# A change to a kernel

A Trainium2 kernel in Tile for eight cores. Each change is traced through the code before it is run; then its result is given, and at the end why.

## The inputs

From the reference program:

~~~python
kernel_name = 'mk_macaron_d1_jaxref_r8_6e2d94'
~~~

The reference program's inputs, by name, type and shape, before any split over the cores:

~~~text
L0_attn_x: bfloat16 [1, 2048, 128]
L0_attn_norm1_w: bfloat16 [128]
L0_attn_norm1_b: bfloat16 [128]
L0_attn_norm2_w: bfloat16 [128]
L0_attn_norm2_b: bfloat16 [128]
L0_attn_wq: bfloat16 [128, 128]
L0_attn_wk: bfloat16 [128, 128]
L0_attn_wv: bfloat16 [128, 128]
L0_attn_wo: bfloat16 [128, 128]
L0_attn_w1: bfloat16 [512, 128]
L0_attn_b1: bfloat16 [512]
L0_attn_w2: bfloat16 [128, 512]
L0_attn_b2: bfloat16 [128]
L0_attn_ls1: bfloat16 [128]
L0_attn_ls2: bfloat16 [128]
L0_ffn_Wr: bfloat16 [128, 8]
L0_ffn_Wu: bfloat16 [7, 128, 512]
L0_ffn_Wg: bfloat16 [7, 128, 512]
L0_ffn_Wd: bfloat16 [7, 512, 128]
L0_ffn_Wu_s: bfloat16 [128, 512]
L0_ffn_Wg_s: bfloat16 [128, 512]
L0_ffn_Wd_s: bfloat16 [512, 128]
~~~

## The kernel

This version passes the check below. Lines that stand in the diff are not repeated here, as marked.

~~~python
import numpy as np
import concourse.bass as bass
import concourse.tile as tile
from concourse import mybir
from concourse.kernels.custom_comms.mesh import tile_mesh_allgather_device
F = mybir.dt.float32
B = mybir.dt.bfloat16
H = mybir.dt.float16
I32 = mybir.dt.int32
ACT = mybir.ActivationFunctionType
OP = mybir.AluOpType
AX = mybir.AxisListType
EPS = 1e-5
WINDOW = 125
def input_shard_spec():
    return {}
def _consts():
    import ml_dtypes
    i = np.arange(128)
    ident = np.eye(128)
    ustrict = (i[:, None] < i[None, :]).astype(np.float64)
    rm = np.zeros((128, 128))
    for e in range(128):
        j = e % 8
        if j < 4:
            rm[e + 4, e] = -1.0
        else:
            rm[e - 4, e] = 1.0
# ... lines 29 to 38 stand in the diff
        t = np.arange(384) + c * 256 - 128
        f = t[None, :] * inv[i % 4][:, None]
# ... lines 41 to 56 stand in the diff
        nc.vector.bn_stats(st[:, b, :], src[:, b, :])
    for b in range(nb):
# ... lines 59 to 115 stand in the diff
    xg = pp.tile([128, 2, 512], F, name="xg", tag="a")
    xs = dp.tile([128, ns], B, name="xs" + sfx)
    n0 = min(7, 512 // cap)
    parts = [(0, 0, n0 * cap)] + ([(1, n0 * cap, ns)] if n0 < 7 else [])
    for pi, lo, hi in parts:
# ... lines 121 to 185 stand in the diff
    mv = dp.tile([128, 3, 2], F, name="mva")
    for b in range(3):
        nc.vector.bn_stats(st[:, b, :], x1[:, b, :])
    for b in range(3):
        nc.vector.bn_aggr(mv[:, b, :], st[:, b, :])
    ln1 = dp.tile([128, 3], F, name="ln1")
# ... lines 192 to 253 stand in the diff
            for i in range(2):
# ... lines 255 to 310 stand in the diff
    out = outs[0]
# ... lines 312 to 321 stand in the diff
        class PP:
            def tile(self, shape, dt, name, tag):
                return pp0.tile(shape, dt, name=name, tag=tag, bufs=2 if tag == "a" else 4)
        k.pp = pp = PP()
# ... lines 326 to 392 stand in the diff
        nc.vector.tensor_tensor(k.Wr_c[:], Wr[:], wm[:], OP.subtract)
        k.Wr_hi = wp.tile([128, 8], B, name="Wr_hi")
        nc.vector.tensor_copy(k.Wr_hi[:], k.Wr_c[:])
# ... lines 396 to 401 stand in the diff
        nc.vector.tensor_copy(k.vec[:], vp_[:])
        k.wkT = wp.tile([128, 256], B, name="wkT")
# ... lines 404 to 410 stand in the diff
        k.wvT = wp.tile([128, 128], B, name="wvT")
        k.woT = wp.tile([128, 128], B, name="woT")
        for s_, dst in ((wsm["wv"], k.wvT), (wos, k.woT)):
            t = pp.tile([128, 128], B, name="wtp2", tag="b")
            nc.tensor.transpose(t[:], s_[:], k.ident)
            nc.scalar.copy(dst[:], t[:])
        w2x = wp.tile([128, 512], B, name="w2x")
# ... lines 418 to 438 stand in the diff
~~~

## The check

Each version is built for the chip and then run in the instruction-level simulator with its race detector on. The run must end, and the outputs must be finite and agree with the reference within bounds. A version can fail by a data race, a semaphore race, a deadlock, NaN or inf, wrong values, a read of memory that it has not written, or a refusal by the build. The simulator fills memory that was never written with NaN and refuses most reads of bytes that still belong to an earlier tile. Tile gives a tile its slot at its first write; tiles of one tag take their slots in the order in which the code first writes them, while other ready work may be reordered; a deadlock over slots is found when the kernel is built. The race detector takes semaphore waits and drains, with what follows from them, as order. Queue order serves between TensorE's matmuls and transposes, except in the row-tile case below; on another engine it does not order a compute instruction's write after an earlier compute instruction's read, whatever the distance. It also counts as data races, when nothing orders them, two engines on one PSUM bank and 32-partition quadrant, reads included; two matmuls from different row tiles of one tiling mode into one bank and quadrant; and two Pool instructions in which different Q7 cores both read or both write the same 16 partitions, the cores being counted from each operand's start partition. A wait on an engine's compute instruction covers its earlier compute instructions. Most reads of SBUF or PSUM bytes last written under another tensor's name are refused, padding included.

## Change 1, to the kernel above

~~~diff
--- before.py
+++ after.py
@@ -29,10 +29,14 @@
     own = ((i[None, :] - i[:, None] >= 0) & (i[None, :] - i[:, None] < WINDOW)).astype(np.float64)
     prev = ((i[None, :] + 128 - i[:, None]) < WINDOW).astype(np.float64)
     qm = ((i[:, None] % 32) // 8 == np.arange(4)[None, :]).astype(np.float64)
-    cb = np.concatenate([ident, rm, ustrict, own, prev, np.ones((128, 128))], 1).astype(ml_dtypes.bfloat16)
+    hsel = (i[:, None] // 8 == np.arange(16)[None, :]).astype(np.float64)
+    selb = np.zeros((128, 16, 128))
+    for h in range(16):
+        selb[h, h, :] = 1.0
+    cb = np.concatenate([ident, ustrict, rm, own, prev, hsel], 1).astype(ml_dtypes.bfloat16)
+    cs = selb[0:16].reshape(16, 2048).astype(ml_dtypes.bfloat16)
     wt = np.tile((8 - np.arange(8))[None, :], (128, 1))
-    cf = np.concatenate([i[:, None], qm, wt, ident], 1).astype(np.float32)
-    ch = np.concatenate([np.tile(np.arange(672)[None, :], (128, 1)), ident], 1).astype(np.float16)
+    cf = np.concatenate([i[:, None], qm, wt], 1).astype(np.float32)
     inv = 1.0 / 10000.0 ** (np.arange(0, 8, 2) / 8.0)
     tab = np.zeros((8, 128, 896), np.float64)
     for c in range(8):
@@ -41,16 +45,24 @@
         tab[c, :, 0:384] = np.cos(f)
         tab[c, :, 384:768] = np.sin(f)
         tab[c, :, 768:896] = prev * (1.0 if c > 0 else 0.0)
-    return cb, cf, ch, tab.astype(np.float16)
+    return cb, cf, cs, tab.astype(np.float16)
 def bcast(ap, shape):
     return ap.broadcast_to(shape)
 class K:
     pass
-def moe(k, src, nb, cap, router_fp32):
+def after(tc, inst, *prevs):
+    for p in prevs:
+        if p is not None:
+            tc.add_manual_dep(inst.ins, p.ins.name, mybir.DependencyInfo(mybir.DependencyClass.NoSync, mybir.DependencyReason.DATA), reason="issue order")
+    return inst
+def moe(k, src, nb, cap, last):
     nc, tc, wp, pp, dp = k.nc, k.tc, k.wp, k.pp, k.dp
     T = nb * 128
     ns = 7 * cap
-    sfx = "1" if router_fp32 is False else "2"
+    sfx = "_m2" if last else "_m1"
+    per = 128 // cap
+    rows = per * cap
+    ng = (7 + per - 1) // per
     st = dp.tile([128, nb, 6], F, name="st" + sfx)
     mv = dp.tile([128, nb, 2], F, name="mv" + sfx)
     for b in range(nb):
@@ -59,57 +71,56 @@
         nc.vector.bn_aggr(mv[:, b, :], st[:, b, :])
     lnv = dp.tile([128, nb], F, name="lnv" + sfx)
     r = dp.tile([128, nb], F, name="r" + sfx)
-    nc.scalar.activation(lnv[:], mv[:, :, 1], ACT.Ln, bias=k.eps[:, 0:1])
-    nc.scalar.activation(r[:], lnv[:], ACT.Exp, scale=-0.5)
-    nc.scalar.preload_act_table(ACT.Silu)
-    if router_fp32:
+    i0 = nc.scalar.activation(lnv[:], mv[:, :, 1], ACT.Ln, bias=k.eps[:, 0:1])
+    after(tc, i0, k.tbl)
+    i1 = nc.scalar.activation(r[:], lnv[:], ACT.Exp, scale=-0.5)
+    k.tbl = after(tc, nc.scalar.preload_act_table(ACT.Silu), i1)
+    L = pp.tile([128, nb, 8], F, name="L", tag="b")
+    if last:
         tp = pp.tile([128, T], F, name="tpf", tag="b")
+        xT = dp.tile([128, T], F, name="xTf")
         for b in range(nb):
             nc.tensor.transpose(tp[:, b * 128:(b + 1) * 128], src[:, b, :], k.ident_f[:])
-        xT = dp.tile([128, T], F, name="xTf")
         nc.vector.tensor_copy(xT[:], tp[:])
-        L = pp.tile([128, nb, 8], F, name="L", tag="b")
         for b in range(nb):
             nc.tensor.matmul(L[:, b, :], lhsT=xT[:, b * 128:(b + 1) * 128], rhs=k.Wr_c[:], start=True, stop=True)
     else:
         tp = pp.tile([128, T], B, name="tpb", tag="b")
-        for b in range(nb):
-            nc.tensor.transpose(tp[:, b * 128:(b + 1) * 128], src[:, b, :], k.ident[:])
         xT = dp.tile([128, T], B, name="xTb")
+        for b in range(nb):
+            nc.tensor.transpose(tp[:, b * 128:(b + 1) * 128], src[:, b, :], k.ident)
         nc.vector.tensor_copy(xT[:], tp[:])
-        L = pp.tile([128, nb, 8], F, name="L", tag="b")
         for b in range(nb):
             nc.tensor.matmul(L[:, b, :], lhsT=xT[:, b * 128:(b + 1) * 128], rhs=k.Wr_hi[:], start=True, stop=False)
             nc.tensor.matmul(L[:, b, :], lhsT=xT[:, b * 128:(b + 1) * 128], rhs=k.Wr_lo[:], start=False, stop=True)
     m = dp.tile([128, nb], F, name="m" + sfx)
+    mb = m[:].unsqueeze(2).broadcast_to([128, nb, 8])
     nc.vector.reduce_max(m[:], L[:], axis=AX.X)
     eq = dp.tile([128, nb, 8], F, name="eq" + sfx)
-    nc.vector.tensor_tensor(eq[:], L[:], bcast(m[:].unsqueeze(2), [128, nb, 8]), OP.is_ge)
-    wt = bcast(k.wt[:].unsqueeze(1), [128, nb, 8])
+    nc.vector.tensor_tensor(eq[:], L[:], mb, OP.is_ge)
+    wt = k.wt.unsqueeze(1).broadcast_to([128, nb, 8])
     nc.vector.tensor_tensor(eq[:], eq[:], wt, OP.mult)
     m2 = dp.tile([128, nb], F, name="m2" + sfx)
     nc.vector.reduce_max(m2[:], eq[:], axis=AX.X)
     oh = dp.tile([128, nb, 8], B, name="oh" + sfx)
-    nc.vector.tensor_tensor(oh[:], wt, bcast(m2[:].unsqueeze(2), [128, nb, 8]), OP.is_equal)
+    nc.vector.tensor_tensor(oh[:], wt, m2[:].unsqueeze(2).broadcast_to([128, nb, 8]), OP.is_equal)
     R = pp.tile([128, nb, 8], F, name="R", tag="b")
-    nc.tensor.matmul(R[:], lhsT=k.ustrict[:], rhs=oh[:], start=True, stop=False)
+    nc.tensor.matmul(R[:], lhsT=k.ones[0:1, :], rhs=k.base[cap][0:1, 0:nb, :], start=True, stop=False)
+    nc.tensor.matmul(R[:], lhsT=k.ustrict, rhs=oh[:], start=False, stop=(nb == 1))
     for d in range(1, nb):
-        nc.tensor.matmul(R[:, d:, :], lhsT=k.ones[:], rhs=oh[:, 0:nb - d, :], start=False, stop=False)
-    nc.tensor.matmul(R[:], lhsT=k.ones[0:1, :], rhs=k.base[cap][0:1, 0:nb, :], start=False, stop=True)
+        nc.tensor.matmul(R[:, d:, :], lhsT=k.ones[:], rhs=oh[:, 0:nb - d, :], start=False, stop=(d == nb - 1))
     sl = dp.tile([128, nb, 8], F, name="sl" + sfx)
     nc.vector.tensor_tensor(sl[:], oh[:], R[:], OP.mult)
     slot = dp.tile([128, nb], F, name="slot" + sfx)
     nc.vector.tensor_reduce(slot[:], sl[:], axis=AX.X, op=OP.add)
-    slot_h = dp.tile([128, nb], H, name="sloth" + sfx)
-    nc.vector.tensor_copy(slot_h[:], slot[:])
     z = dp.tile([128, nb, 128], B, name="z" + sfx)
     for b in range(nb):
         nc.vector.tensor_scalar(z[:, b, :], src[:, b, :], mv[:, b, 0:1], r[:, b:b + 1], OP.subtract, OP.mult)
     zp = pp.tile([128, T], B, name="zp", tag="b")
     for b in range(nb):
-        nc.tensor.transpose(zp[:, b * 128:(b + 1) * 128], z[:, b, :], k.ident[:])
+        nc.tensor.transpose(zp[:, b * 128:(b + 1) * 128], z[:, b, :], k.ident)
     zT = dp.tile([128, T], B, name="zT" + sfx)
-    nc.scalar.copy(zT[:], zp[:])
+    after(tc, nc.scalar.copy(zT[:], zp[:]), k.tbl)
     P = dp.tile([128, nb, ns], B, name="P" + sfx)
     for b in range(nb):
         nc.vector.tensor_scalar(P[:, b, :], k.iota_h[:, 0:ns], slot[:, b:b + 1], None, OP.is_equal)
@@ -121,65 +132,90 @@
         for b in range(nb):
             nc.tensor.matmul(xg[:, pi, 0:hi - lo], lhsT=z[:, b, :], rhs=P[:, b, lo:hi], start=(b == 0), stop=(b == nb - 1))
     for pi, lo, hi in parts:
-        nc.vector.tensor_copy(xs[:, lo:hi], xg[:, pi, 0:hi - lo])
+        after(tc, nc.scalar.copy(xs[:, lo:hi], xg[:, pi, 0:hi - lo]), k.tbl)
+    acc = pp.tile([128, nb, 128], F, name="acc", tag="b")
+    opened = [False]
+    def add(out_, lhsT, rhs, stop=False):
+        nc.tensor.matmul(out_, lhsT=lhsT, rhs=rhs, start=not opened[0], stop=stop, skip_group_check=True)
+        opened[0] = True
     hs = dp.tile([128, 4, T], B, name="hs" + sfx)
     for c in range(4):
         a = pp.tile([128, 2, 512], F, name="a", tag="a")
+        nc.tensor.matmul(a[:, 1, 0:T], lhsT=k.Wg_s[:, c::4], rhs=zT[:], start=True, stop=True)
         nc.tensor.matmul(a[:, 0, 0:T], lhsT=k.Wu_s[:, c::4], rhs=zT[:], start=True, stop=True)
-        nc.tensor.matmul(a[:, 1, 0:T], lhsT=k.Wg_s[:, c::4], rhs=zT[:], start=True, stop=True)
         s = dp.tile([128, T], B, name="s_sh" + sfx, tag="s" + sfx, bufs=3)
-        nc.scalar.activation(s[:], a[:, 1, 0:T], ACT.Silu)
+        after(tc, nc.scalar.activation(s[:], a[:, 1, 0:T], ACT.Silu), k.tbl)
         nc.vector.scalar_tensor_tensor(hs[:, c, :], s[:], 0.5, a[:, 0, 0:T], OP.mult, OP.mult)
-    sh = pp.tile([128, nb, 128], F, name="sh", tag="b")
+    tok = (lambda b: slice(b, None, 2)) if last else (lambda b: slice(b * 128, (b + 1) * 128))
     for b in range(nb):
         for c in range(4):
-            nc.tensor.matmul(sh[:, b, :], lhsT=hs[:, c, b * 128:(b + 1) * 128], rhs=k.Wd_s[:, c, :], start=(c == 0), stop=(c == 3))
-    xsh = dp.tile([128, nb, 128], F, name="xsh" + sfx)
-    nc.vector.tensor_tensor(xsh[:], src[:], sh[:], OP.add)
-    srow = pp.tile([128, T], F, name="srow", tag="b")
-    for b in range(nb):
-        nc.tensor.matmul(srow[:, b * 128:(b + 1) * 128], lhsT=bcast(slot_h[:, b:b + 1], [128, 128]), rhs=k.ident_h[:], start=True, stop=True)
-    srow_h = dp.tile([128, T], H, name="srowh" + sfx)
-    nc.scalar.copy(srow_h[:], srow[:])
-    PT = dp.tile([cap, 7, T], B, name="PT" + sfx)
-    for e in range(7):
-        nc.gpsimd.tensor_scalar(PT[:, e, :], srow_h[0:cap, :], float(e * cap), k.iota_p[0:cap, 0:1], OP.subtract, OP.is_equal)
+            add(acc[:, b, :], hs[:, c, tok(b)], k.Wd_s[:, c, :])
+    if last:
+        hl = dp.tile([128, 2, 2, 128], B, name="hl")
+        nc.gpsimd.tensor_copy(hl[:, 0], src[:])
+        nc.gpsimd.tensor_tensor(hl[:, 1], src[:], hl[:, 0], OP.subtract)
+        for b in range(2):
+            for i in range(2):
+                for q in range(2):
+                    add(acc[64 * q:64 * q + 64, b, :], k.ident[:, b::2], hl[:, i, q, :])
+    else:
+        add(acc[:], k.ident, src[:])
     ta = dp.tile([128, nb, 8], F, name="ta" + sfx)
     tb = dp.tile([128, nb, 8], F, name="tb" + sfx)
-    nc.vector.tensor_tensor(ta[:], bcast(m[:].unsqueeze(2), [128, nb, 8]), L[:], OP.subtract)
-    nc.gpsimd.tensor_tensor(ta[:], ta[:], bcast(r[:].unsqueeze(2), [128, nb, 8]), OP.mult)
-    nc.scalar.activation(tb[:], ta[:], ACT.Tanh, scale=0.5)
+    nc.vector.tensor_tensor(ta[:], mb, L[:], OP.subtract)
+    nc.gpsimd.tensor_tensor(ta[:], ta[:], r[:].unsqueeze(2).broadcast_to([128, nb, 8]), OP.mult)
+    after(tc, nc.scalar.activation(tb[:], ta[:], ACT.Tanh, scale=0.5), k.tbl)
     nc.gpsimd.tensor_scalar(ta[:], tb[:], 1.0, None, OP.add)
     nc.vector.reciprocal(ta[:], ta[:])
     nc.gpsimd.tensor_scalar(tb[:], tb[:], -1.0, 1.0, OP.mult, OP.add)
     nc.gpsimd.tensor_tensor(ta[:], ta[:], tb[:], OP.mult)
     p = dp.tile([128, nb], F, name="p" + sfx)
     nc.vector.tensor_reduce(p[:], ta[:], axis=AX.X, op=OP.add)
-    nc.vector.reciprocal(p[:], p[:])
-    y = dp.tile([cap, 7, 128], B, name="y" + sfx)
-    yp = [pp.tile([cap, 4, 128], F, name="yp", tag="b") for _ in range(2)]
-    for e in range(7):
-        a = pp.tile([128, 2, 512], F, name="a", tag="a")
-        for half, W in ((1, k.Wg), (0, k.Wu)):
+    ph = dp.tile([128, nb], H, name="ph" + sfx)
+    with nc.allow_low_precision(reason="weight of a bf16 operand"):
+        nc.vector.reciprocal(ph[:], p[:])
+    pq = pp.tile([128, 8], F, name="pq", tag="b")
+    for g in range(ng):
+        for b in range(nb):
+            w = min(rows, ns - g * rows)
+            nc.tensor.matmul(pq[0:w, g:g + 1], lhsT=P[:, b, g * rows:g * rows + w], rhs=ph[:, b:b + 1], start=(b == 0), stop=(b == nb - 1))
+    ps = dp.tile([rows, ng], F, name="psl" + sfx)
+    for lo, hi, w in ([(0, ng, rows)] if 7 % per == 0 else [(0, ng - 1, rows), (ng - 1, ng, cap)]):
+        nc.vector.tensor_copy(ps[0:w, lo:hi], pq[0:w, lo:hi])
+    slot_h = dp.tile([128, nb], H, name="sloth" + sfx)
+    nc.vector.tensor_copy(slot_h[:], slot[:])
+    srow = pp.tile([128, T], F, name="srow", tag="b")
+    for b in range(nb):
+        nc.tensor.matmul(srow[:, b * 128:(b + 1) * 128], lhsT=slot_h[:, b:b + 1].broadcast_to([128, 128]), rhs=k.ident, start=True, stop=True)
+    srow_h = dp.tile([128, T], H, name="srowh" + sfx)
+    nc.vector.tensor_copy(srow_h[:], srow[:])
+    PT = dp.tile([rows, ng, T], B, name="PT" + sfx)
+    for g in range(ng):
+        nc.vector.tensor_scalar(PT[:, g, :], srow_h[0:rows, :], float(g * rows), k.iota_p[0:rows, 0:1], OP.subtract, OP.is_equal)
+    y = dp.tile([rows, ng, 128], B, name="y" + sfx)
+    for g in range(ng):
+        es = list(range(g * per, min(7, g * per + per)))
+        if g % 4 == 0:
+            yp = pp.tile([rows, 4, 128], F, name="yp", tag="b")
+        for e in es:
+            a = pp.tile([128, 2, 512], F, name="a", tag="a")
+            for half, W in ((1, k.Wg), (0, k.Wu)):
+                for c in range(4):
+                    nc.tensor.matmul(a[:, half, c * cap:(c + 1) * cap], lhsT=W[:, e, c::4], rhs=xs[:, e * cap:(e + 1) * cap], start=True, stop=True)
+            s = dp.tile([128, 4 * cap], B, name="s_e" + sfx, tag="s" + sfx, bufs=3)
+            after(tc, nc.scalar.activation(s[:], a[:, 1, 0:4 * cap], ACT.Silu), k.tbl)
+            h = dp.tile([128, 4 * cap], B, name="h_e" + sfx, tag="h" + sfx, bufs=3)
+            nc.vector.tensor_tensor(h[:], s[:], a[:, 0, 0:4 * cap], OP.mult)
+            o = (e - es[0]) * cap
             for c in range(4):
-                nc.tensor.matmul(a[:, half, c * cap:(c + 1) * cap], lhsT=W[:, e, c::4], rhs=xs[:, e * cap:(e + 1) * cap], start=True, stop=True)
-        s = dp.tile([128, 4 * cap], B, name="s_e" + sfx, tag="s" + sfx, bufs=3)
-        nc.scalar.activation(s[:], a[:, 1, 0:4 * cap], ACT.Silu)
-        h = dp.tile([128, 4 * cap], B, name="h_e" + sfx, tag="h" + sfx, bufs=3)
-        nc.vector.tensor_tensor(h[:], s[:], a[:, 0, 0:4 * cap], OP.mult)
-        for c in range(4):
-            nc.tensor.matmul(yp[e // 4][:, e % 4, :], lhsT=h[:, c * cap:(c + 1) * cap], rhs=k.Wd[:, e, c, :], start=(c == 0), stop=(c == 3))
-        if e == 3:
-            nc.scalar.copy(y[:, 0:4, :], yp[0][:])
-        if e == 6:
-            nc.scalar.copy(y[:, 4:7, :], yp[1][:, 0:3, :])
-    acc = pp.tile([128, nb, 128], F, name="acc", tag="b")
-    xo = dp.tile([128, nb, 128], F, name="xo" + sfx)
-    for b in range(nb):
-        for e in range(7):
-            nc.tensor.matmul(acc[:, b, :], lhsT=PT[:, e, b * 128:(b + 1) * 128], rhs=y[:, e, :], start=(e == 0), stop=(e == 6))
-        nc.vector.scalar_tensor_tensor(xo[:, b, :], acc[:, b, :], p[:, b:b + 1], xsh[:, b, :], OP.mult, OP.add)
-    return xo
+                nc.tensor.matmul(yp[o:o + cap, g % 4, :], lhsT=h[:, c * cap:(c + 1) * cap], rhs=k.Wd[:, e, c, :], start=(c == 0), stop=(c == 3))
+        w = len(es) * cap
+        li = nc.scalar.activation(y[0:w, g, :], yp[0:w, g % 4, :], ACT.Copy, scale=ps[0:w, g:g + 1])
+        after(tc, li, k.tbl)
+        for b in range(nb):
+            add(acc[:, b, :], PT[0:w, g, tok(b)], y[0:w, g, :], stop=(g == ng - 1))
+    k.act_last = li
+    return acc
 def attention(k, x1):
     nc, tc, wp, pp, dp = k.nc, k.tc, k.wp, k.pp, k.dp
     st = dp.tile([128, 3, 6], F, name="sta")
@@ -192,62 +228,83 @@
     ln2 = dp.tile([128, 3], F, name="ln2")
     r1 = dp.tile([128, 3], F, name="r1")
     r12 = dp.tile([128, 3], F, name="r12")
-    nc.scalar.activation(ln2[:], mv[:, :, 1], ACT.Ln, bias=k.eps[:, 1:2], scale=1.0 + EPS)
+    after(tc, nc.scalar.activation(ln2[:], mv[:, :, 1], ACT.Ln, bias=k.eps[:, 1:2], scale=1.0 + EPS), k.tbl)
     nc.scalar.activation(r12[:], ln2[:], ACT.Exp, scale=-0.5)
-    nc.scalar.activation(ln1[:], mv[:, :, 1], ACT.Ln, bias=k.eps[:, 0:1])
+    after(tc, nc.scalar.activation(ln1[:], mv[:, :, 1], ACT.Ln, bias=k.eps[:, 0:1]), k.tbl)
     nc.scalar.activation(r1[:], ln1[:], ACT.Exp, scale=-0.5)
     zh = dp.tile([128, 3, 128], B, name="zh")
     for b in range(3):
         nc.vector.tensor_scalar(zh[:, b, :], x1[:, b, :], mv[:, b, 0:1], r12[:, b:b + 1], OP.subtract, OP.mult)
     zhp = pp.tile([128, 384], B, name="zhp", tag="b")
     for b in range(3):
-        nc.tensor.transpose(zhp[:, b * 128:(b + 1) * 128], zh[:, b, :], k.ident[:])
+        nc.tensor.transpose(zhp[:, b * 128:(b + 1) * 128], zh[:, b, :], k.ident)
     hT = dp.tile([128, 384], B, name="hT")
     nc.vector.tensor_scalar(hT[:], zhp[:], k.vec[:, 0:1], k.vec[:, 1:2], OP.mult, OP.add)
     kp = pp.tile([128, 2, 512], F, name="kp", tag="a")
-    nc.tensor.matmul(kp[:, 0, 0:384], lhsT=k.wkT[:, 0:128], rhs=hT[:], start=True, stop=True)
-    nc.tensor.matmul(kp[:, 1, 0:384], lhsT=k.wkT[:, 128:256], rhs=hT[:], start=True, stop=True)
+    for i in range(2):
+        nc.tensor.matmul(kp[:, i, 0:384], lhsT=k.wkT[:, i * 128:i * 128 + 128], rhs=hT[:], start=True, stop=True)
     qp = pp.tile([128, 2, 512], F, name="qp", tag="a")
-    nc.tensor.matmul(qp[:, 0, 0:256], lhsT=k.wqT[:, 0:128], rhs=hT[:, 128:384], start=True, stop=True)
-    nc.tensor.matmul(qp[:, 1, 0:256], lhsT=k.wqT[:, 128:256], rhs=hT[:, 128:384], start=True, stop=True)
+    for i in range(2):
+        nc.tensor.matmul(qp[:, i, 0:256], lhsT=k.wqT[:, i * 128:i * 128 + 128], rhs=hT[:, 128:384], start=True, stop=True)
     vp = pp.tile([128, 3, 128], F, name="vp", tag="b")
     for b in range(3):
         nc.tensor.matmul(vp[:, b, :], lhsT=hT[:, b * 128:(b + 1) * 128], rhs=k.wvT[:], start=True, stop=True)
-    cos, sin = k.tab[:, 0:384], k.tab[:, 384:768]
-    t1 = dp.tile([128, 384], F, name="t1")
-    t2 = dp.tile([128, 384], F, name="t2")
+    ksq = dp.tile([128, 384], B, name="ksq")
+    qsq = dp.tile([128, 256], B, name="qsq")
+    nc.scalar.activation(ksq[:], kp[:, 0, 0:384], ACT.Square)
+    kab = dp.tile([128, 2, 384], B, name="kab")
+    nc.scalar.copy(kab[:], kp[:, :, 0:384])
+    nc.scalar.activation(qsq[:], qp[:, 0, 0:256], ACT.Square)
+    kn = pp.tile([16, 384], F, name="kn", tag="b")
+    nc.tensor.matmul(kn[:], lhsT=k.hsel, rhs=ksq[:], start=True, stop=True)
+    qn = pp.tile([16, 256], F, name="qn", tag="b")
+    nc.tensor.matmul(qn[:], lhsT=k.hsel, rhs=qsq[:], start=True, stop=True)
+    tab2 = k.tab[:, 0:768].rearrange("p (a t) -> p a t", a=2)
+    tq = dp.tile([128, 2, 256], B, name="tq")
+    nc.vector.tensor_tensor(tq[:], qp[:, :, 0:256], tab2[:, :, 128:384], OP.mult)
+    qr = dp.tile([128, 256], B, name="qr")
+    nc.vector.tensor_tensor(qr[:], tq[:, 0, :], tq[:, 1, :], OP.add)
+    kmx = dp.tile([16, 1], F, name="kmx")
+    nc.vector.reduce_max(kmx[:], kn[:], axis=AX.X)
+    tk = dp.tile([128, 2, 384], B, name="tk")
+    nc.vector.tensor_tensor(tk[:], kab[:], tab2, OP.mult)
     kr = dp.tile([128, 384], B, name="kr")
-    nc.vector.tensor_tensor(t1[:], kp[:, 0, 0:384], cos, OP.mult)
-    nc.vector.tensor_tensor(t2[:], kp[:, 1, 0:384], sin, OP.mult)
-    nc.gpsimd.tensor_tensor(kr[:], t1[:], t2[:], OP.add)
-    t3 = dp.tile([128, 256], F, name="t3")
-    t4 = dp.tile([128, 256], F, name="t4")
-    qr = dp.tile([128, 256], B, name="qr")
-    nc.vector.tensor_tensor(t3[:], qp[:, 0, 0:256], cos[:, 128:384], OP.mult)
-    nc.vector.tensor_tensor(t4[:], qp[:, 1, 0:256], sin[:, 128:384], OP.mult)
-    nc.vector.tensor_tensor(qr[:], t3[:], t4[:], OP.add)
-    qm = dp.tile([128, 2, 4, 128], B, name="qm")
-    for qb in range(2):
-        for j in range(4):
-            nc.vector.tensor_scalar(qm[:, qb, j, :], qr[:, qb * 128:(qb + 1) * 128], k.qmask[:, j:j + 1], None, OP.mult)
+    nc.vector.tensor_tensor(kr[:], tk[:, 0, :], tk[:, 1, :], OP.add)
+    bnd = dp.tile([16, 256], F, name="bnd")
+    nc.vector.tensor_scalar(bnd[:], qn[:], kmx[:, 0:1], 1e-12, OP.mult, OP.add)
+    nc.scalar.activation(bnd[:], bnd[:], ACT.Ln)
+    nc.scalar.activation(bnd[:], bnd[:], ACT.Exp, scale=0.5)
+    RT8 = float(np.sqrt(8.0))
+    nm = dp.tile([16, 256], B, name="nm")
+    nc.vector.tensor_scalar(nm[:], bnd[:], -1.02, 75.0 * RT8, OP.mult, OP.add)
+    qm = dp.tile([128, 4, 256], B, name="qm")
+    for j in range(4):
+        nc.vector.tensor_scalar(qm[:, j, :], qr[:], k.qmask[:, j:j + 1], None, OP.mult)
     va = dp.tile([128, 3, 16, 9], B, name="va")
     nc.gpsimd.memset(va[:, :, :, 8:9], 1.0)
-    for b in range(3):
-        nc.scalar.copy(va[:, b, :, 0:8], vp[:, b, :].rearrange("p (h d) -> p h d", d=8))
-    o = dp.tile([128, 2, 128], B, name="o")
+    nc.vector.tensor_copy(va[:, :, :, 0:8], vp[:].rearrange("p b (h d) -> p b h d", d=8))
+    zr = dp.tile([128, 2, 128], F, name="zr")
+    b1 = dp.tile([128, 2, 128], F, name="bb1")
+    xb = dp.tile([128, 2, 128], F, name="xb")
+    h2T = dp.tile([128, 2, 128], B, name="h2T")
+    fps, fTs = [], []
+    lastexp = None
     for qb in range(2):
         Ps = []
         for kb in (qb, qb + 1):
             P = dp.tile([128, 16, 128], B, name="Pa", tag="Pa", bufs=4)
-            mask = k.own[:] if kb == qb + 1 else (k.tab[:, 768:896] if qb == 0 else k.prev[:])
+            mask = k.own if kb == qb + 1 else (k.tab[:, 768:896] if qb == 0 else k.prev)
             for gh in range(2):
                 s = pp.tile([128, 2, 512], F, name="s", tag="a")
                 for gi in range(2):
                     g = gh * 2 + gi
                     nc.tensor.matmul(s[:, gi, :], lhsT=kr[32 * g:32 * g + 32, kb * 128:(kb + 1) * 128],
-                                     rhs=qm[32 * g:32 * g + 32, qb, :, :], start=True, stop=True)
-                nc.scalar.activation(P[:, gh * 8:gh * 8 + 8, :], s[:].rearrange("p a b -> p (a b)").rearrange("p (h q) -> p h q", q=128), ACT.Exp, scale=float(1.0 / np.sqrt(8.0)), bias=k.eps[:, 2:3])
-                nc.vector.tensor_tensor(P[:, gh * 8:gh * 8 + 8, :], P[:, gh * 8:gh * 8 + 8, :], bcast(mask.unsqueeze(1), [128, 8, 128]), OP.mult)
+                                     rhs=qm[32 * g:32 * g + 32, :, qb * 128:(qb + 1) * 128], start=True, stop=False, skip_group_check=True)
+                    for j in range(4):
+                        nc.tensor.matmul(s[:, gi, j * 128:(j + 1) * 128], lhsT=k.selb[:, 4 * g + j, :], rhs=nm[:, qb * 128:(qb + 1) * 128],
+                                         start=False, stop=(j == 3), skip_group_check=True)
+                lastexp = nc.scalar.activation(P[:, gh * 8:gh * 8 + 8, :], s[:].rearrange("p a b -> p (a b)").rearrange("p (h q) -> p h q", q=128), ACT.Exp, scale=1.0 / RT8)
+                nc.vector.tensor_tensor(P[:, gh * 8:gh * 8 + 8, :], P[:, gh * 8:gh * 8 + 8, :], mask.unsqueeze(1).broadcast_to([128, 8, 128]), OP.mult)
             Ps.append(P)
         op = pp.tile([128, 16, 9], F, name="op", tag="b")
         for h in range(16):
@@ -255,56 +312,45 @@
                 nc.tensor.matmul(op[:, h, :], lhsT=Ps[i][:, h, :], rhs=va[:, qb + i, h, :], start=(i == 0), stop=(i == 1))
         rd = dp.tile([128, 16], F, name="rd", bufs=2)
         nc.vector.reciprocal(rd[:], op[:, :, 8])
-        nc.vector.tensor_tensor(o[:, qb, :].rearrange("p (h d) -> p h d", d=8), op[:, :, 0:8], bcast(rd[:].unsqueeze(2), [128, 16, 8]), OP.mult)
-    zr = dp.tile([128, 2, 128], F, name="zr")
-    for b in range(2):
-        nc.gpsimd.tensor_scalar(zr[:, b, :], x1[:, b + 1, :], mv[:, b + 1, 0:1], r1[:, b + 1:b + 2], OP.subtract, OP.mult)
-    b1 = dp.tile([128, 2, 128], F, name="bb1")
-    st2 = dp.tile([128, 2, 6], F, name="st2")
-    mv2 = dp.tile([128, 2, 2], F, name="mv2")
-    lnb = dp.tile([128, 2], F, name="lnb")
-    rb = dp.tile([128, 2], F, name="rb")
-    zb = dp.tile([128, 2, 128], B, name="zb")
-    oTp = pp.tile([128, 256], B, name="oTp", tag="b")
-    oT = dp.tile([128, 256], B, name="oT")
+        o = dp.tile([128, 128], B, name="o", bufs=2)
+        nc.vector.tensor_tensor(o[:].rearrange("p (h d) -> p h d", d=8), op[:, :, 0:8], rd[:].unsqueeze(2).broadcast_to([128, 16, 8]), OP.mult)
+        nc.vector.tensor_scalar(zr[:, qb, :], x1[:, qb + 1, :], mv[:, qb + 1, 0:1], r1[:, qb + 1:qb + 2], OP.subtract, OP.mult)
+        oTp = pp.tile([128, 128], B, name="oTp", tag="b")
+        nc.tensor.transpose(oTp[:], o[:], k.ident)
+        oT = dp.tile([128, 128], B, name="oT", bufs=2)
+        nc.vector.tensor_copy(oT[:], oTp[:])
+        ao = pp.tile([128, 128], F, name="ao", tag="b")
+        nc.tensor.matmul(ao[:], lhsT=oT[:], rhs=k.woT[:], start=True, stop=True)
+        nc.vector.tensor_tensor(b1[:, qb, :], ao[:], zr[:, qb, :], OP.add)
+        st2 = dp.tile([128, 6], F, name="st2", bufs=2)
+        mv2 = dp.tile([128, 2], F, name="mv2", bufs=2)
+        nc.vector.bn_stats(st2[:], b1[:, qb, :])
+        nc.vector.bn_aggr(mv2[:], st2[:])
+        lnb = dp.tile([128, 1], F, name="lnb", bufs=2)
+        rb = dp.tile([128, 1], F, name="rb", bufs=2)
+        nc.scalar.activation(lnb[:], mv2[:, 1:2], ACT.Ln, bias=k.eps[:, 0:1])
+        li = nc.scalar.activation(rb[:], lnb[:], ACT.Exp, scale=-0.5)
+        zb = dp.tile([128, 128], B, name="zb", bufs=2)
+        nc.vector.tensor_scalar(zb[:], b1[:, qb, :], mv2[:, 0:1], rb[:, 0:1], OP.subtract, OP.mult)
+        zbp = pp.tile([128, 128], B, name="zbp", tag="b")
+        nc.tensor.transpose(zbp[:], zb[:], k.ident)
+        nc.vector.tensor_scalar(h2T[:, qb, :], zbp[:], k.vec[:, 2:3], k.vec[:, 3:4], OP.mult, OP.add)
+        nc.vector.tensor_tensor(xb[:, qb, :], x1[:, qb + 1, :], b1[:, qb, :], OP.add)
+    k.tbl = after(tc, nc.scalar.preload_act_table(ACT.Gelu), li, lastexp)
+    x2 = dp.tile([128, 2, 128], F, name="x2")
     for qb in range(2):
-        nc.tensor.transpose(oTp[:, qb * 128:(qb + 1) * 128], o[:, qb, :], k.ident[:])
-    nc.vector.tensor_copy(oT[:], oTp[:])
-    ao = pp.tile([128, 2, 128], F, name="ao", tag="b")
-    for qb in range(2):
-        nc.tensor.matmul(ao[:, qb, :], lhsT=oT[:, qb * 128:(qb + 1) * 128], rhs=k.woT[:], start=True, stop=True)
-    nc.vector.tensor_tensor(b1[:], ao[:], zr[:], OP.add)
-    for qb in range(2):
-        nc.vector.bn_stats(st2[:, qb, :], b1[:, qb, :])
-    for qb in range(2):
-        nc.vector.bn_aggr(mv2[:, qb, :], st2[:, qb, :])
-    nc.scalar.activation(lnb[:], mv2[:, :, 1], ACT.Ln, bias=k.eps[:, 0:1])
-    nc.scalar.activation(rb[:], lnb[:], ACT.Exp, scale=-0.5)
-    nc.scalar.preload_act_table(ACT.Gelu)
-    for qb in range(2):
-        nc.vector.tensor_scalar(zb[:, qb, :], b1[:, qb, :], mv2[:, qb, 0:1], rb[:, qb:qb + 1], OP.subtract, OP.mult)
-    zbp = pp.tile([128, 256], B, name="zbp", tag="b")
-    for qb in range(2):
-        nc.tensor.transpose(zbp[:, qb * 128:(qb + 1) * 128], zb[:, qb, :], k.ident[:])
-    h2T = dp.tile([128, 256], B, name="h2T")
-    nc.vector.tensor_scalar(h2T[:], zbp[:], k.vec[:, 2:3], k.vec[:, 3:4], OP.mult, OP.add)
-    fp = pp.tile([128, 4, 256], F, name="fp", tag="a")
-    fT = dp.tile([128, 4, 256], B, name="fT")
-    for c in range(4):
-        nc.tensor.matmul(fp[:, c, :], lhsT=k.w1T[:, c, :], rhs=h2T[:], start=True, stop=False)
-        nc.tensor.matmul(fp[:, c, :], lhsT=k.b1row[0:1, c::4], rhs=k.ones2[0:1, :], start=False, stop=True)
-        if c % 2 == 1:
-            nc.scalar.activation(fT[:, c - 1:c + 1, :], fp[:, c - 1:c + 1, :], ACT.Gelu)
-    xb = dp.tile([128, 2, 128], F, name="xb")
-    nc.gpsimd.tensor_tensor(xb[:], x1[:, 1:3, :], b1[:], OP.add)
-    nc.scalar.preload_act_table_set("natural_log_exp_and_others")
-    fo = pp.tile([128, 2, 128], F, name="fo", tag="b")
-    for qb in range(2):
+        fp = pp.tile([128, 4, 128], F, name="fp", tag="b")
+        fT = dp.tile([128, 4, 128], B, name="fT", bufs=2)
         for c in range(4):
-            nc.tensor.matmul(fo[:, qb, :], lhsT=fT[:, c, qb * 128:(qb + 1) * 128], rhs=k.w2T[:, c, :], start=(c == 0), stop=False)
-        nc.tensor.matmul(fo[:, qb, :], lhsT=k.ones[0:1, :], rhs=k.b2s[0:1, :], start=False, stop=True)
-    x2 = dp.tile([128, 2, 128], F, name="x2")
-    nc.vector.tensor_tensor(x2[:], fo[:], xb[:], OP.add)
+            nc.tensor.matmul(fp[:, c, :], lhsT=k.w1T[:, c, :], rhs=h2T[:, qb, :], start=True, stop=False)
+            nc.tensor.matmul(fp[:, c, :], lhsT=k.b1row[0:1, c::4], rhs=k.ones[0:1, :], start=False, stop=True)
+        li = after(tc, nc.scalar.activation(fT[:], fp[:], ACT.Gelu), k.tbl)
+        fo = pp.tile([128, 128], F, name="fo", tag="b")
+        for c in range(4):
+            nc.tensor.matmul(fo[:], lhsT=fT[:, c, :], rhs=k.w2T[:, c, :], start=(c == 0), stop=False)
+        nc.tensor.matmul(fo[:], lhsT=k.ones[0:1, :], rhs=k.b2s[0:1, :], start=False, stop=True)
+        nc.vector.tensor_tensor(x2[:, qb, :], fo[:], xb[:, qb, :], OP.add)
+    k.tbl = after(tc, nc.scalar.preload_act_table_set("natural_log_exp_and_others"), li)
     return x2
 def kernel(tc, ins, outs):
     nc = tc.nc
@@ -312,10 +358,10 @@
     k = K()
     k.nc, k.tc = nc, tc
     i_ = {n.replace("L0_attn_", "").replace("L0_ffn_", ""): v[:] for n, v in ins.items()}
-    cb, cf, ch, tab = _consts()
+    cb, cf, cs, tab = _consts()
     cb_d = nc.inline_tensor(cb, name="cst_b")
     cf_d = nc.inline_tensor(cf, name="cst_f")
-    ch_d = nc.inline_tensor(ch, name="cst_h")
+    cs_d = nc.inline_tensor(cs, name="cst_s")
     tab_d = nc.inline_tensor(tab, name="cst_tab")
     with tc.sbuf_pool(name="w", bufs=1) as wp, tc.sbuf_pool(name="d", bufs=1) as dp, tc.psum_pool(name="ps", bufs=1) as pp0:
         k.wp, k.dp = wp, dp
@@ -326,67 +372,73 @@
         pid = nc.sync.partition_id()
         off = nc.sync.snap(pid * 256)
         hoff = nc.sync.snap((pid * 256 + 1920) % 2048)
-        cbt = wp.tile([128, 768], B, name="cbt")
+        cbt = wp.tile([128, 656], B, name="cbt")
         nc.scalar.dma_start(out=cbt[:], in_=cb_d[:])
-        cft = wp.tile([128, 141], F, name="cft")
-        nc.scalar.dma_start(out=cft[:], in_=cf_d[:])
-        cht = wp.tile([128, 800], H, name="cht")
-        nc.scalar.dma_start(out=cht[:], in_=ch_d[:])
-        k.ident, k.rm2, k.ustrict = cbt[:, 0:128], cbt[:, 0:256], cbt[:, 256:384]
-        k.own, k.prev, k.ones = cbt[:, 384:512], cbt[:, 512:640], cbt[:, 640:768]
-        k.iota_p, k.qmask, k.wt, k.ident_f = cft[:, 0:1], cft[:, 1:5], cft[:, 5:13], cft[:, 13:141]
-        k.iota_h, k.ident_h = cht[:, 0:672], cht[:, 672:800]
+        k.ident, k.rm2, k.ustrict = cbt[:, 0:128], cbt[:, 256:384], cbt[:, 128:256]
+        k.own, k.prev, k.hsel = cbt[:, 384:512], cbt[:, 512:640], cbt[:, 640:656]
         x = i_["x"]
         xt = wp.tile([128, 3, 128], B, name="xt")
         nc.sync.dma_start(out=xt[:, 1:3, :], in_=x[0, bass.ds(off, 256), :].rearrange("(b p) d -> p b d", p=128))
         nc.sync.dma_start(out=xt[:, 0, :], in_=x[0, bass.ds(hoff, 128), :])
-        k.tab = wp.tile([128, 896], H, name="tab")
         k.Wu_s = wp.tile([128, 512], B, name="Wu_s")
         k.Wg_s = wp.tile([128, 512], B, name="Wg_s")
         k.Wd_s = wp.tile([128, 4, 128], B, name="Wd_s")
         nc.scalar.dma_start(out=k.Wg_s[:], in_=i_["Wg_s"])
         nc.scalar.dma_start(out=k.Wu_s[:], in_=i_["Wu_s"])
+        k.tbl = nc.scalar.preload_act_table_set("natural_log_exp_and_others")
         Wr = wp.tile([128, 8], B, name="Wr")
         nc.gpsimd.dma_start(out=Wr[:], in_=i_["Wr"])
+        cft = wp.tile([128, 13], F, name="cft")
+        nc.gpsimd.dma_start(out=cft[:], in_=cf_d[:])
+        k.iota_p, k.qmask, k.wt = cft[:, 0:1], cft[:, 1:5], cft[:, 5:13]
         vrow = wp.tile([6, 128], B, name="vrow")
-        for j, n in enumerate(["norm1_w", "norm1_b", "norm2_w", "norm2_b", "ls1", "ls2"]):
-            nc.gpsimd.dma_start(out=vrow[j:j + 1, :], in_=i_[n].unsqueeze(0))
         k.b1row = wp.tile([1, 512], B, name="b1row")
-        nc.gpsimd.dma_start(out=k.b1row[:], in_=i_["b1"].unsqueeze(0))
         br = wp.tile([1, 2, 128], B, name="br")
-        nc.gpsimd.dma_start(out=br[:, 0, :], in_=i_["b2"].unsqueeze(0))
-        nc.gpsimd.dma_start(out=br[:, 1, :], in_=i_["ls2"].unsqueeze(0))
+        k.selb = wp.tile([16, 16, 128], B, name="selb")
         k.Wu = wp.tile([128, 7, 512], B, name="Wu")
         k.Wg = wp.tile([128, 7, 512], B, name="Wg")
         k.Wd = wp.tile([128, 7, 4, 128], B, name="Wd")
-        nc.sync.dma_start(out=k.Wd_s[:], in_=i_["Wd_s"].rearrange("(p c) d -> p c d", c=4))
-        for lo, hi in ((0, 1), (1, 3), (3, 5), (5, 7)):
+        k.tab = wp.tile([128, 896], H, name="tab")
+        wsm = {n: wp.tile([128, 128], B, name=n + "_sb") for n in ("wk", "wq", "wv", "wo")}
+        w1s = wp.tile([128, 4, 128], B, name="w1s")
+        w2s = wp.tile([128, 512], B, name="w2s")
+        def load_experts(lo, hi):
             nc.sync.dma_start(out=k.Wg[:, lo:hi, :], in_=i_["Wg"][lo:hi].rearrange("e p f -> p e f"))
             nc.sync.dma_start(out=k.Wu[:, lo:hi, :], in_=i_["Wu"][lo:hi].rearrange("e p f -> p e f"))
             nc.sync.dma_start(out=k.Wd[:, lo:hi, :, :], in_=i_["Wd"][lo:hi].rearrange("e (p c) d -> p e c d", c=4))
-        wsm = {}
+        load_experts(0, 1)
+        nc.sync.dma_start(out=k.Wd_s[:], in_=i_["Wd_s"].rearrange("(p c) d -> p c d", c=4))
+        load_experts(1, 3)
+        load_experts(3, 5)
         for n in ("wk", "wq", "wv", "wo"):
-            wsm[n] = wp.tile([128, 128], B, name=n + "_sb")
             nc.sync.dma_start(out=wsm[n][:], in_=i_[n])
+        load_experts(5, 7)
         nc.sync.dma_start(out=k.tab[:], in_=tab_d[bass.ds(pid, 1), :, :].rearrange("a p f -> (a p) f"))
-        w1s = wp.tile([128, 4, 128], B, name="w1s")
         nc.sync.dma_start(out=w1s[:], in_=i_["w1"].rearrange("(p c) d -> p c d", c=4))
-        w2s = wp.tile([128, 512], B, name="w2s")
         nc.sync.dma_start(out=w2s[:], in_=i_["w2"])
-        k.eps = wp.tile([128, 3], F, name="eps")
-        nc.gpsimd.memset(k.eps[:, 0:1], EPS)
-        nc.gpsimd.memset(k.eps[:, 1:2], EPS * EPS); nc.gpsimd.memset(k.eps[:, 2:3], -30.0)
-        k.ones2 = wp.tile([1, 256], B, name="ones2")
-        nc.gpsimd.memset(k.ones2[:], 1.0)
+        k.eps = wp.tile([128, 2], F, name="eps")
+        nc.vector.memset(k.eps[:, 0:1], EPS)
+        nc.vector.memset(k.eps[:, 1:2], EPS * EPS)
+        k.ones = wp.tile([128, 128], B, name="ones")
+        nc.vector.memset(k.ones[:], 1.0)
+        mcol = wp.tile([128, 128], B, name="mcol")
+        nc.vector.memset(mcol[:], 1.0 / 128.0)
         k.base = {}
         for cap in (96, 64):
             bt = wp.tile([1, 3, 8], B, name="base%d" % cap)
             for e in range(8):
-                nc.gpsimd.memset(bt[:, :, e:e + 1], float(cap * e) if e < 7 else 16384.0)
+                nc.vector.memset(bt[:, :, e:e + 1], float(cap * e) if e < 7 else 16384.0)
             k.base[cap] = bt
-        nc.scalar.preload_act_table_set("natural_log_exp_and_others")
-        mcol = wp.tile([128, 128], B, name="mcol")
-        nc.gpsimd.memset(mcol[:], 1.0 / 128.0)
+        k.iota_h = wp.tile([128, 672], H, name="iota_h")
+        nc.gpsimd.iota(k.iota_h[:], pattern=[[1, 672]], base=0, channel_multiplier=0, allow_small_or_imprecise_dtypes=True)
+        for j, n in enumerate(["norm1_w", "norm1_b", "norm2_w", "norm2_b", "ls1", "ls2"]):
+            nc.gpsimd.dma_start(out=vrow[j:j + 1, :], in_=i_[n].unsqueeze(0))
+        nc.gpsimd.dma_start(out=k.b1row[:], in_=i_["b1"].unsqueeze(0))
+        nc.gpsimd.dma_start(out=br[:, 0, :], in_=i_["b2"].unsqueeze(0))
+        nc.gpsimd.dma_start(out=br[:, 1, :], in_=i_["ls2"].unsqueeze(0))
+        nc.gpsimd.dma_start(out=k.selb[:], in_=cs_d[:].rearrange("p (h q) -> p h q", q=128))
+        k.ident_f = wp.tile([128, 128], F, name="ident_f")
+        nc.vector.tensor_copy(k.ident_f[:], k.ident)
         wm = pp.tile([128, 8], F, name="wm", tag="b")
         nc.tensor.matmul(wm[:], lhsT=mcol[:], rhs=Wr[:], start=True, stop=True)
         k.Wr_c = wp.tile([128, 8], F, name="Wr_c")
@@ -396,6 +448,7 @@
         k.Wr_lo = wp.tile([128, 8], B, name="Wr_lo")
         nc.vector.tensor_tensor(k.Wr_lo[:], k.Wr_c[:], k.Wr_hi[:], OP.subtract)
         x1 = moe(k, xt, 3, 96, False)
+        k.tbl = after(tc, nc.scalar.preload_act_table_set("natural_log_exp_and_others"), k.act_last)
         vp_ = pp.tile([128, 6], B, name="vecp", tag="b")
         nc.tensor.transpose(vp_[:], vrow[:], k.ident[0:6, 0:6])
         k.vec = wp.tile([128, 6], F, name="vec")
@@ -404,7 +457,8 @@
         k.wqT = wp.tile([128, 256], B, name="wqT")
         for n, dst in (("wk", k.wkT), ("wq", k.wqT)):
             t = pp.tile([128, 256], F, name="wtp", tag="b")
-            nc.tensor.matmul(t[:], lhsT=wsm[n][:], rhs=k.rm2, start=True, stop=True)
+            nc.tensor.matmul(t[:, 0:128], lhsT=wsm[n][:], rhs=k.ident, start=True, stop=True)
+            nc.tensor.matmul(t[:, 128:256], lhsT=wsm[n][:], rhs=k.rm2, start=True, stop=True)
             nc.scalar.copy(dst[:], t[:])
         wos = wp.tile([128, 128], B, name="wos")
         nc.gpsimd.tensor_scalar(wos[:], wsm["wo"][:], k.vec[:, 4:5], None, OP.mult)
@@ -418,21 +472,22 @@
         nc.gpsimd.tensor_scalar(w2x[:], w2s[:], k.vec[:, 5:6], None, OP.mult)
         k.w1T = wp.tile([128, 4, 128], B, name="w1T")
         k.w2T = wp.tile([128, 4, 128], B, name="w2T")
-        t = pp.tile([128, 4, 128], B, name="wtp3", tag="b")
-        for c in range(4):
-            nc.tensor.transpose(t[:, c, :], w1s[:, c, :], k.ident)
-        nc.scalar.copy(k.w1T[:], t[:])
-        t = pp.tile([128, 4, 128], B, name="wtp4", tag="b")
-        for c in range(4):
-            nc.tensor.transpose(t[:, c, :], w2x[:, c::4], k.ident)
-        nc.scalar.copy(k.w2T[:], t[:])
         k.b2s = wp.tile([1, 128], B, name="b2s")
         nc.gpsimd.tensor_tensor(k.b2s[:], br[:, 0, :], br[:, 1, :], OP.mult)
-        nc.scalar.preload_act_table_set("natural_log_exp_and_others")
+        def ffn_weights():
+            t = pp.tile([128, 4, 128], B, name="wtp3", tag="b")
+            for c in range(4):
+                nc.tensor.transpose(t[:, c, :], w1s[:, c, :], k.ident)
+            nc.vector.tensor_copy(k.w1T[:], t[:])
+            t = pp.tile([128, 4, 128], B, name="wtp4", tag="b")
+            for c in range(4):
+                nc.tensor.transpose(t[:, c, :], w2x[:, c::4], k.ident)
+            nc.vector.tensor_copy(k.w2T[:], t[:])
+        ffn_weights()
         x2 = attention(k, x1)
-        x3 = moe(k, x2, 2, 64, True)
+        acc = moe(k, x2, 2, 64, True)
         xo = dp.tile([128, 2, 128], B, name="xob")
-        nc.vector.tensor_copy(xo[:], x3[:])
+        nc.vector.tensor_copy(xo[:], acc[:])
         every = wp.tile([128, 8, 256], B, name="every")
         tile_mesh_allgather_device(tc, every[:], xo[:].rearrange("p b d -> p (b d)"), "R p f -> S p R f", replica_groups=[list(range(8))])
-        nc.sync.dma_start(out=out[0].rearrange("(r b p) d -> p r b d", p=128, b=2), in_=every[:].rearrange("p r (b d) -> p r b d", b=2))
+        nc.sync.dma_start(out=out[0].rearrange("(r p b) d -> p r (b d)", p=128, b=2), in_=every[:])
~~~

### Trace

1. The hunks in diff order.
   - `_consts`: `cb` becomes ident, ustrict, rm, own, prev, hsel (5·128+16 = 656 columns). New `cs` is [16, 2048]; `cf` shrinks to 13 columns.
   - `moe` head: `after` adds NoSync edges. `L` (tag b) is declared before `tp`, and the table loads are chained.
   - Router: `R` starts with the base row, then ustrict, then the shifted sums.
   - Experts: one PSUM tile `acc` (tag b) takes shared experts, residual and routed experts. `pq`, `ps`, `PT` and `y` are grouped by `per`; `moe` returns `acc`.
   - `attention`: reads `x1` from PSUM. New `kn`, `qn`, `bnd`, `nm`; score banks get extra matmuls with `k.selb`; the tail runs per `qb`.
   - `kernel`: DMA order, `k.ones`, `k.iota_h`, `k.selb`, `k.ident_f`, FFN weights, output layout.

2. Constants. `k.ident` is 0:128, `k.ustrict` 128:256, `k.rm2` 256:384, own 384:512, prev 512:640, hsel 640:656, matching the order in `cb`. `wtp` now uses two matmuls, with ident and with rm, which equals the former 256-wide product. `k.ones` is memset on Vector before use; `k.iota_h` is written by `nc.gpsimd.iota`; `k.selb` is loaded whole from `cs_d`. Each name has its writer.

3. Does tag b deadlock? Four slots, one bank each, plus tag a with two slots of two banks, give 8 banks. First-write order in the first `moe`: tp, L, R, zp, acc, pq, srow, yp, yp. Slots: `acc` replaces a dead `tp`, `pq` replaces R or zp, and `srow` takes another dead one. The first `yp` needs `L` freed, whose last read is the `ta` subtract on Vector, which waits for no later slot. The second `yp` (g=4) takes `pq` or `srow`, both read earlier. `acc` then lives through attention as `x1`, leaving three slots. `vp`, `kn`, `qn` fill them; `op` needs one, and `kn` frees after `kmx`. No cycle appears.

4. Is `x1` in PSUM read by a forbidden engine? The `zr` line is now `nc.vector.tensor_scalar`, `xb` is `nc.vector.tensor_tensor`, and statistics are Vector. Pool's `hl` operations read `x2`, which is in SBUF. Closed.

5. Does `acc` accumulate correctly? `start=not opened[0]` holds only for the first matmul, `acc[:, 0, :]`, whose M of 128 covers four quadrants. The Trainium skill's PSUM page says this clears the whole bank's bits on those quadrants, so later groups overwrite at first touch and then add. In the second `moe`, `tok(b)` is `slice(b, None, 2)`, so partition p, block b holds token 2p+b. The residual writes partitions 64q+m from row 2m+b of block q: token 128q+2m+b = 2(64q+m)+b. The output pattern "(r p b) d" matches it.

6. Grouped experts. For cap 96: per 1, rows 96, ng 7; `yp` is allocated at g=0 and g=4. For cap 64: per 2, rows 128, ng 4; e=0 goes to rows 0:64, e=1 to 64:128, and g=3 has e=6 only with w=64. `ps` copies 0:3 at 128 rows and 3:4 at 64, so nothing unwritten is read. `pq` column groups finish one by one, so the clearing of bits by a later start does no harm.

7. `R`. The base matmul covers all of `R`; ustrict and shifted ones add. With nb=3 the stop falls on `R[:, 2:, :]`. On the chip `last_mm` has no effect by the same PSUM page; the values are the same sum. How the builder treats the partial stop is not printed.

8. Numerics of the new bound. `nm` = 75·√8 − 1.02·|q||kmax|, and the score is at most |q||k|, so the exponent is at most about 75; exp(75) is about 3.7e32, inside fp32 and bf16 even when 125 terms are summed. No infinity follows.

9. The score banks. The first matmul is `lhsT=kr[32 * g:32 * g + 32, ...]` into `s[:, gi, :]`, with `start=True`. It is followed by four of `lhsT=k.selb[:, 4 * g + j, :], rhs=nm[:, ...]` into `s[:, gi, j * 128:(j + 1) * 128]`, `start=False`. Which row tiles do they occupy? The Trainium skill's TensorE page takes the row position from where the operands start in SBUF, in 32-row strips.
   - gh=0, gi=0, g=0: `kr` at partitions 0-31, row tile 0; `selb` and `nm` are [16, ...] at partitions 0-15, also row tile 0. Queue order serves.
   - gh=0, gi=1, g=1: `kr` at partitions 32-63, row tile 1. `selb[:, 4..7]` still starts at partition 0 with K=16, row tile 0. Both need one 32-row strip and have an M of 128, hence one tiling mode, and both write bank gi=1 of `s`, all four quadrants.
   - gh=1, gi=1, g=3: `kr` at 96-127, row tile 3, against row tile 0 again, one bank.

10. Is there an order between the two? Both are on TensorE, adjacent in the inner loop, with no engine between them. Tile gives two TensorE instructions queue order only, which does not cover different row tiles. The check states that queue order serves except across row tiles and counts two matmuls from different row tiles of one mode into one bank and quadrant as a race. Could the shared `nm` operand add a wait? It orders `nm`'s Vector write before the matmul, not the `kr` matmul's completion. The earlier form gave each bank one matmul from one row tile, so it had no such pair. The conflict stands for g=1, 2, 3 in each of four `kb` passes.

11. Do the K=1 matmuls in `R`, `fp` and `fo` show the same fault? They use a 32-row tile beside 128-row ones: different modes, so the rule for one mode does not bite.

12. Weighing. Slots, layout and accumulation hold. The partial stop on `R` remains a small unknown at build. The score pair in steps 9 and 10 occurs on every schedule, since nothing in this kernel orders it, and should be reported as a race on PSUM in attention before any output is compared.

Verdict before the run: it fails with a data race (chance of passing: 7 in 100).

### Result

The version failed with a data race.

~~~text
concourse.bass_interp.WorkerRaceCondition: Worker process crashed during simulation: 1 (exit code 1), 2 (exit code 1), 3 (exit code 1), 4 (exit code 1), 5 (exit code 1), 6 (exit code 1), 7 (exit code 1), 8 (exit code 1)
Worker 1 raised bass_rust.PsumBankConflict: PSUM bank conflict (core 0): PE WRITE(s_629) and the earlier PE WRITE(s_629) both use PSUM bank 5, partitions 0-31, and nothing orders them: the earlier instruction is PE instruction #414 and engine PE is only synchronized with PE instructions through #400. PSUM collision: two Tensor Engine matmuls from different row tiles (stationary operands at SBUF partitions 32 and 0, tiling mode 32x128) write the same PSUM bank quadrant (partitions 0-127 and 0-127) without ordering. The PE array runs different row tiles of one tiling mode concurrently; on trn2 t [cut]
Prior Instruction I-635 :  PE Matmult out=[dt.float32@s_629_set+512:[[1024, 128], [1, 512]]] in=[dt.bfloat16@qm_616_set+32768:[[1024, 32], [256, 4], [1, 128]], dt.bfloat16@kr_608_set+12288:[[384, 32], [1, 128]]] start_tensor_calc=True stop_tensor_calc=False tile_size=(32, 128) tile_position=(32, 0) ldweights=False  layer=timed_kernel
Current Instruction I-636 :  PE Matmult out=[dt.float32@s_629_set+512:[[1024, 128], [1, 128]]] in=[dt.bfloat16@nm_614_set:[[256, 16], [1, 128]], dt.bfloat16@selb_123_set+512:[[2048, 16], [1, 128]]] start_tensor_calc=False stop_tensor_calc=False tile_size=(32, 128) tile_position=(0, 0) ldweights=False  layer=timed_kernel
Prior Instruction Traceback:
File "kernel.py", line 487, in kernel
x2 = attention(k, x1)
File "kernel.py", line 301, in attention
nc.tensor.matmul(s[:, gi, :], lhsT=kr[32 * g:32 * g + 32, kb * 128:(kb + 1) * 128],
~~~

## Trying a fix

Steps 9 and 10 found it: PE #414, I-635, writes `s_629` from `kr` at partition 32, and I-636 follows with `selb` and `nm` at partition 0, mode 32x128, bank 5. The repair must put each bound's operands in row tile g, beside `kr`.

~~~diff
--- before.py
+++ after.py
@@ -30,10 +30,8 @@
     prev = ((i[None, :] + 128 - i[:, None]) < WINDOW).astype(np.float64)
     qm = ((i[:, None] % 32) // 8 == np.arange(4)[None, :]).astype(np.float64)
-    hsel = (i[:, None] // 8 == np.arange(16)[None, :]).astype(np.float64)
-    selb = np.zeros((128, 16, 128))
-    for h in range(16):
-        selb[h, h, :] = 1.0
+    hsel = (i[:, None] // 8 == i[None, :] // 8).astype(np.float64)
+    selb = np.repeat((i[:, None] % 32 == 8 * np.arange(4)[None, :]).astype(np.float64), 128, axis=1)
     cb = np.concatenate([ident, ustrict, rm, own, prev, hsel], 1).astype(ml_dtypes.bfloat16)
-    cs = selb[0:16].reshape(16, 2048).astype(ml_dtypes.bfloat16)
+    cs = selb.astype(ml_dtypes.bfloat16)
     wt = np.tile((8 - np.arange(8))[None, :], (128, 1))
     cf = np.concatenate([i[:, None], qm, wt], 1).astype(np.float32)
@@ -256,7 +254,7 @@
     nc.scalar.copy(kab[:], kp[:, :, 0:384])
     nc.scalar.activation(qsq[:], qp[:, 0, 0:256], ACT.Square)
-    kn = pp.tile([16, 384], F, name="kn", tag="b")
+    kn = pp.tile([128, 384], F, name="kn", tag="b")
     nc.tensor.matmul(kn[:], lhsT=k.hsel, rhs=ksq[:], start=True, stop=True)
-    qn = pp.tile([16, 256], F, name="qn", tag="b")
+    qn = pp.tile([128, 256], F, name="qn", tag="b")
     nc.tensor.matmul(qn[:], lhsT=k.hsel, rhs=qsq[:], start=True, stop=True)
     tab2 = k.tab[:, 0:768].rearrange("p (a t) -> p a t", a=2)
@@ -265,5 +263,5 @@
     qr = dp.tile([128, 256], B, name="qr")
     nc.vector.tensor_tensor(qr[:], tq[:, 0, :], tq[:, 1, :], OP.add)
-    kmx = dp.tile([16, 1], F, name="kmx")
+    kmx = dp.tile([128, 1], F, name="kmx")
     nc.vector.reduce_max(kmx[:], kn[:], axis=AX.X)
     tk = dp.tile([128, 2, 384], B, name="tk")
@@ -271,10 +269,10 @@
     kr = dp.tile([128, 384], B, name="kr")
     nc.vector.tensor_tensor(kr[:], tk[:, 0, :], tk[:, 1, :], OP.add)
-    bnd = dp.tile([16, 256], F, name="bnd")
+    bnd = dp.tile([128, 256], F, name="bnd")
     nc.vector.tensor_scalar(bnd[:], qn[:], kmx[:, 0:1], 1e-12, OP.mult, OP.add)
     nc.scalar.activation(bnd[:], bnd[:], ACT.Ln)
     nc.scalar.activation(bnd[:], bnd[:], ACT.Exp, scale=0.5)
     RT8 = float(np.sqrt(8.0))
-    nm = dp.tile([16, 256], B, name="nm")
+    nm = dp.tile([128, 256], B, name="nm")
     nc.vector.tensor_scalar(nm[:], bnd[:], -1.02, 75.0 * RT8, OP.mult, OP.add)
     qm = dp.tile([128, 4, 256], B, name="qm")
@@ -302,5 +300,5 @@
                                      rhs=qm[32 * g:32 * g + 32, :, qb * 128:(qb + 1) * 128], start=True, stop=False, skip_group_check=True)
                     for j in range(4):
-                        nc.tensor.matmul(s[:, gi, j * 128:(j + 1) * 128], lhsT=k.selb[:, 4 * g + j, :], rhs=nm[:, qb * 128:(qb + 1) * 128],
+                        nc.tensor.matmul(s[:, gi, j * 128:(j + 1) * 128], lhsT=k.selb[32 * g:32 * g + 32, j, :], rhs=nm[32 * g:32 * g + 32, qb * 128:(qb + 1) * 128],
                                          start=False, stop=(j == 3), skip_group_check=True)
                 lastexp = nc.scalar.activation(P[:, gh * 8:gh * 8 + 8, :], s[:].rearrange("p a b -> p (a b)").rearrange("p (h q) -> p h q", q=128), ACT.Exp, scale=1.0 / RT8)
@@ -373,8 +371,8 @@
         off = nc.sync.snap(pid * 256)
         hoff = nc.sync.snap((pid * 256 + 1920) % 2048)
-        cbt = wp.tile([128, 656], B, name="cbt")
+        cbt = wp.tile([128, 768], B, name="cbt")
         nc.scalar.dma_start(out=cbt[:], in_=cb_d[:])
         k.ident, k.rm2, k.ustrict = cbt[:, 0:128], cbt[:, 256:384], cbt[:, 128:256]
-        k.own, k.prev, k.hsel = cbt[:, 384:512], cbt[:, 512:640], cbt[:, 640:656]
+        k.own, k.prev, k.hsel = cbt[:, 384:512], cbt[:, 512:640], cbt[:, 640:768]
         x = i_["x"]
         xt = wp.tile([128, 3, 128], B, name="xt")
@@ -395,5 +393,5 @@
         k.b1row = wp.tile([1, 512], B, name="b1row")
         br = wp.tile([1, 2, 128], B, name="br")
-        k.selb = wp.tile([16, 16, 128], B, name="selb")
+        k.selb = wp.tile([128, 4, 128], B, name="selb")
         k.Wu = wp.tile([128, 7, 512], B, name="Wu")
         k.Wg = wp.tile([128, 7, 512], B, name="Wg")
~~~

Each head's norm now stands on its own eight partitions, and `selb` picks row 32g + 8j, so `kr` and bound share row tile g and queue order serves. `kn` still fits one bank; `selb` shrinks from 4096 to 1024 bytes per partition, while `cbt` grows by 224. The bound's value is unchanged. The remaining risk is a hidden fault in the later tail or the second `moe`, whose column tiles and 64-row matmul look sound. Chance of passing: 84 in 100.

The patched version passed the check.

The run confirms that all five score matmuls of a bank may share row tile g, and that the later tail and the second `moe` hold; the patched version was not run on a chip. It cures the fault: the operands moved and no wait was added. The try says that the repair must do this, but a wait for the `kr` matmul before the bound's matmuls would have ordered the writes too. It gives up the 16-row form: `nm` now repeats each head's bound on eight partitions, of which `selb` picks one. No other printed place needs the same mending.

## Why change 1 failed

The deciding rule is in the message: the PE array runs different row tiles of one tiling mode concurrently, so two of them that write one PSUM bank and quadrant need an order that the queue does not give. Before the change each score bank took a single matmul, so there was no pair to order. A chip would be harmed: the Trainium skill's PSUM page reports a measured error 1004 at four or more fp32 columns per matmul, and here they write 512 and 128.

The trace in hindsight. Steps 9 and 10 decided it, and both hold. The count of g=1, 2, 3 in four `kb` passes holds too (two `qb` by two `kb`); the printed message names only g=1, the first of them, at which that worker's simulation stopped.

The patched version keeps the partial stop on `R` doubted in step 7, so the build accepts it, and the K=1 matmuls of step 11, so the check accepts them. The trace named no second fault, and the passing run showed none.

To carry over. When a matmul is added that writes a PSUM bank, compare the start partitions of its SBUF operands with those of the other matmuls of the same tiling mode that write that bank and a common quadrant, in its accumulation group or not: if they fall in different row tiles, issue order on TensorE does not order the writes.
